# A change to a kernel

A Trainium2 kernel in Tile for eight cores. Each change is traced through the code before it is run; then its result is given, and at the end why.

## The inputs

From the reference program:

~~~python
kernel_name = 'mk_seq_postln_d1_jaxref_r4_3b8f8a'
~~~

The reference program's inputs, by name, type and shape, before any split over the cores:

~~~text
L0_attn_hidden_states: bfloat16 [8, 512, 512]
L0_attn_in_proj_w: bfloat16 [2048, 512]
L0_attn_conv_w: bfloat16 [1024, 4]
L0_attn_conv_b: bfloat16 [1024]
L0_attn_x_proj_w: bfloat16 [64, 1024]
L0_attn_dt_proj_w: bfloat16 [1024, 32]
L0_attn_dt_proj_b: bfloat16 [1024]
L0_attn_A_log: bfloat16 [1024, 16]
L0_attn_D: bfloat16 [1024]
L0_attn_out_proj_w: bfloat16 [512, 1024]
L0_ffn_gate_w: bfloat16 [8, 512]
L0_ffn_expert_w: bfloat16 [8, 512, 512]
L0_ffn_expert_b: bfloat16 [8, 512]
~~~

## The kernel

This version passes the check below.

~~~python
from concourse import mybir
import concourse.bass as bass
F32 = mybir.dt.float32
BF = mybir.dt.bfloat16
FH = mybir.dt.float16
AF = mybir.ActivationFunctionType
ALU = mybir.AluOpType
AX = ("core_a", "core_b", "hbm")
T = 128
NCH = 4
M = 8
NS = 16
NG = NCH * M * 4
NPE = 8
def input_shard_spec():
    return {
        "L0_attn_hidden_states": (AX, None, None),
        "L0_ffn_expert_w": (AX, None, None),
        "L0_attn_out_proj_w": (None, AX),
    }
def kernel(tc, ins, outs):
    nc = tc.nc
    PS = bass.MemoryType.PSUM
    g = {k.split("_", 2)[2] if k.startswith("L0_attn") or k.startswith("L0_ffn") else k: v for k, v in ins.items()}
    hid, w_in, conv_w, conv_b = g["hidden_states"], g["in_proj_w"], g["conv_w"], g["conv_b"]
    w_x, w_dt, b_dt, A_log, D_, w_o = g["x_proj_w"], g["dt_proj_w"], g["dt_proj_b"], g["A_log"], g["D"], g["out_proj_w"]
    gate_w, ew, eb = g["gate_w"], g["expert_w"], g["expert_b"]
    out = outs[0]
    groups = [list(range(8))]
    NPM = 4
    from contextlib import ExitStack
    with ExitStack() as st:
        pool = lambda name, bufs, **k: st.enter_context(tc.tile_pool(name=name, bufs=bufs, **k))
        cst = pool("cst", 1)
        stg = pool("stg", 2)
        wk = pool("wk", 2)
        wk1 = pool("wk1", 1)
        wk3 = pool("wk3", 3)
        dr = pool("dr", 2, space=bass.MemoryType.DRAM)
        pA = pool("pA", 1, space=PS)
        pB = pool("pB", 7 - 1 - NPM, space=PS)
        pY = pool("pY", 1, space=PS)
        pM = pool("pM", NPM, space=PS)
        st.enter_context(tc.manual_schedule(engines=None))
        x_sb = cst.tile([128, NCH, 512], BF, name="x_sb")
        ident = cst.tile([128, 128], BF, name="ident")
        identh = cst.tile([128, 128], FH, name="identh")
        ones = cst.tile([128, T], BF, name="ones")
        cw16 = cst.tile([128, M, 5], BF, name="cw16")
        cw = cst.tile([128, M, 5], F32, name="cw")
        smallw = wk3.tile([128, 2048], BF, name="h")
        xpn = smallw[:, 0:1024]
        dtn = smallw[:, 1024:2048].rearrange("p (m k) -> p m k", m=M)
        al = cst.tile([128, M, NS], BF, name="al")
        A32 = cst.tile([128, M, NS], F32, name="A32")
        D16 = cst.tile([128, M], BF, name="D16")
        gwn = wk3.tile([128, 512], BF, name="te")
        ebp = cst.tile([128, 512], BF, name="ebp")
        bias1 = cst.tile([128, 1], F32, name="bias1")
        g16 = cst.tile([128, 128], BF, name="g16")
        wT = cst.tile([128, 4, 2048], BF, name="wT")
        wall = cst.tile([128, 8, 5, 512], BF, name="wall")
        Dw = cst.tile([128, M, 5, 128], BF, name="Dw")
        DA = cst.tile([128, M, NPE, 128], BF, name="DA")
        DD = cst.tile([128, M, 128], BF, name="DD")
        xpT = cst.tile([128, M, 128], BF, name="xpT")
        dtT = cst.tile([128, 1024], BF, name="dtT")
        gwT = cst.tile([128, 4, 128], BF, name="gwT")
        hl = cst.tile([128, M, NS], BF, name="hl")
        NDA = 8
        dAb = [cst.tile([128, 4, T], F32, name=f"dA{i}") for i in range(NDA)]
        py4 = pY.tile([128, 4, T], F32, name="py4")
        wxs = stg.tile([128, 8, 512], BF, name="stg")
        wzs = stg.tile([128, 8, 512], BF, name="stg")
        nc.sync.dma_start(out=x_sb[:, 0, :], in_=hid[0, 0:128, :])
        def ld_wx(i):
            nc.sync.dma_start(out=wxs[:, 2 * i:2 * i + 2, :], in_=w_in[256 * i:256 * i + 256, :].rearrange("(m p) k -> p m k", p=128))
        for i in range(4):
            ld_wx(i)
        nc.scalar.dma_start(out=cw16[:, :, 0:4], in_=conv_w[:, :].rearrange("(m p) k -> p m k", p=128))
        nc.scalar.dma_start(out=cw16[:, :, 4:5], in_=conv_b[:].rearrange("(m p o) -> p m o", p=128, o=1))
        nc.scalar.dma_start(out=al[:], in_=A_log[:, :].rearrange("(m p) n -> p m n", p=128))
        nc.gpsimd.memset(ident[:], 1.0)
        nc.gpsimd.affine_select(out=ident[:], in_=ident[:], pattern=[[-1, 128]], compare_op=ALU.is_equal, fill=0.0, base=0, channel_multiplier=1)
        nc.gpsimd.memset(bias1[:], 1.0)
        nc.gpsimd.affine_select(out=bias1[:], in_=bias1[:], pattern=[[0, 1]], compare_op=ALU.is_equal, fill=0.0, base=-32, channel_multiplier=1)
        nc.vector.memset(smallw[:], 0.0)
        nc.vector.memset(ones[:], 1.0)
        nc.vector.memset(gwn[:], 0.0)
        nc.vector.memset(ebp[:], 0.0)
        nc.vector.memset(g16[:], 0.0)
        for i in range(NDA):
            nc.vector.memset(dAb[i][:, :, 0:1], 0.0)
        nc.sync.dma_start(out=xpn[0:32, :], in_=w_x[0:32, :])
        nc.sync.dma_start(out=xpn[64:80, :], in_=w_x[48:64, :])
        nc.sync.dma_start(out=xpn[96:112, :], in_=w_x[32:48, :])
        nc.sync.dma_start(out=dtn[:, :, 0:32], in_=w_dt[:, :].rearrange("(m p) k -> p m k", p=128))
        nc.sync.dma_start(out=dtn[:, :, 32:33], in_=b_dt[:].rearrange("(m p o) -> p m o", p=128, o=1))
        for i in range(2):
            nc.sync.dma_start(out=wzs[:, 4 * i:4 * i + 4, :], in_=w_in[1024 + 512 * i:1536 + 512 * i, :].rearrange("(m p) k -> p m k", p=128))
        nc.sync.dma_start(out=D16[:], in_=D_[:].rearrange("(m p) -> p m", p=128))
        nc.sync.dma_start(out=x_sb[:, 1:4, :], in_=hid[0, 128:512, :].rearrange("(c p) k -> p c k", p=128))
        nc.sync.dma_start(out=gwn[0:8, :], in_=gate_w[:, :])
        alt = [0]
        only = {"p": None}
        def pmt(dt=F32, shape=(4, 128)):
            if only["p"]:
                p, nm = only["p"]
                return p.tile([128, *shape], dt, name=nm)
            if wide[0]:
                alt[0] = (alt[0] + 1) % 7
                p, nm = [(pM, "pm"), (pB, "pb"), (pM, "pm"), (pA, "pa"), (pM, "pm"), (pB, "pb"), (pM, "pm")][alt[0]]
                return p.tile([128, *shape], dt, name=nm)
            return pM.tile([128, *shape], dt, name="pm")
        wide = [True]
        def acopy(d, s):
            nc.scalar.copy(d, s)
        def vcopy(d, s):
            nc.vector.tensor_copy(d, s)
        def transpose4(dst, srcs, ev, dt=BF):
            p = pmt(dt)
            for j, s in enumerate(srcs):
                nc.tensor.transpose(p[:, j, :], s, (ident if dt == BF else identh)[:])
            ev(dst, p[:])
        def load_exp_ln(sid=6):
            nc.scalar.add_instruction(mybir.InstLoadActFuncSet(name=nc.get_next_instruction_name(), act_func_set_id=sid, engine=mybir.EngineType.Activation))
        def prep_w(half, m, ev):
            src = wzs if half else wxs
            mm = half * 8 + m
            transpose4(wT[:, :, mm * 128:(mm + 1) * 128], [src[:, m, kt * 128:(kt + 1) * 128] for kt in range(4)], ev)
        def prep_Dw(hf):
            for m, k in [(m, k) for m in range(hf * 4, hf * 4 + 4) for k in range(4)] + [(m, 4) for m in range(hf * 4, hf * 4 + 4)]:
                if True:
                    nc.vector.tensor_scalar(out=Dw[:, m, k, :], in0=ident[:], scalar1=cw[:, m, k:k + 1], scalar2=None, op0=ALU.mult)
        def prep_Dw_p(hf):
            sl = slice(hf * 4, hf * 4 + 4)
            nc.gpsimd.tensor_tensor(out=Dw[:, sl], in0=ident[:].unsqueeze(1).unsqueeze(1).to_broadcast([128, 4, 5, 128]),
                                    in1=cw16[:, sl].unsqueeze(3).to_broadcast([128, 4, 5, 128]), op=ALU.mult)
        def prep_xpT(hf, ev):
            transpose4(xpT[:, hf * 4:hf * 4 + 4, :], [xpn[:, (hf * 4 + j) * 128:(hf * 4 + j + 1) * 128] for j in range(4)], ev)
        def prep_dtT(hf, ev):
            transpose4(dtT[:, hf * 512:(hf + 1) * 512].rearrange("p (j d) -> p j d", j=4), [dtn[:, hf * 4 + j, :] for j in range(4)], ev)
        def prep_DA_v(m):
            for i in range(NPE):
                n = i + 4 * (i // 4)
                nc.vector.tensor_scalar(out=DA[:, m, i, :], in0=ident[:], scalar1=A32[:, m, n:n + 1], scalar2=None, op0=ALU.mult)
        def prep_DA_p(m):
            for i in range(2):
                nc.gpsimd.tensor_tensor(out=DA[:, m, 4 * i:4 * i + 4, :], in0=ident[:].unsqueeze(1).to_broadcast([128, 4, 128]),
                                        in1=A32[:, m, 8 * i:8 * i + 4].unsqueeze(2).to_broadcast([128, 4, 128]), op=ALU.mult)
        def prep_DD():
            nc.gpsimd.tensor_tensor(out=DD[:], in0=ident[:].unsqueeze(1).to_broadcast([128, M, 128]),
                                    in1=D16[:].unsqueeze(2).to_broadcast([128, M, 128]), op=ALU.mult)
        own = {}
        def own_load():
            own["n"] = stg.tile([128, 8, 512], BF, name="stg")
            nc.sync.dma_start(out=own["n"][:, 0:4, :], in_=ew[0].rearrange("(a p) k -> p a k", p=128))
            nc.sync.dma_start(out=own["n"][:, 4, :].rearrange("p (a k) -> p a k", a=4), in_=w_o[:, :].rearrange("(a p) k -> p a k", p=128))
            nc.sync.dma_start(out=ebp[0:8, :], in_=eb[:, :])
            own["t"] = stg.tile([128, 8, 512], BF, name="stg")
        def own_T(i):
            n, t = own["n"], own["t"]
            if i < 4:
                srcs = [n[:, a, i * 128:(i + 1) * 128] for a in range(4)]
            else:
                srcs = [n[:, 4, a * 128:(a + 1) * 128] for a in range(4)]
            transpose4(t[:, i, :].rearrange("p (a o) -> p a o", a=4), srcs, vcopy)
        def own_send():
            with tc.collective(replica_groups=groups, shared_outs=[wall[:]], sems=1) as cc:
                (recv,) = cc.sems
                inc = cc.remote_dma_broadcast_einops(wall[:], own["t"][:, 0:5, :], remote_sem=recv, repeat="R p a f -> S p R a f")
                cc.wait_inc(recv, inc, acquire=[wall[:]])
        def prep_gate():
            transpose4(gwT[:], [gwn[:, kt * 128:(kt + 1) * 128] for kt in range(4)], acopy)
        S = [dict() for _ in range(NCH)]
        def pro_xT(c):
            s = S[c]
            s["xT"] = wk.tile([128, 4, T], BF, name="xT")
            transpose4(s["xT"][:], [x_sb[:, c, kt * 128:(kt + 1) * 128] for kt in range(4)], acopy)
            s["xin"] = wk.tile([128, M, 3 + T], FH, name="xin")
            if c == 0:
                nc.gpsimd.memset(s["xin"][:, :, 0:3], 0.0)
            else:
                nc.gpsimd.tensor_copy(s["xin"][:, :, 0:3], S[c - 1]["xin"][:, :, T:T + 3])
        def mm_w(c, p, j, m):
            for kt in range(4):
                nc.tensor.matmul(p[:, j, :], wT[:, kt, m * 128:(m + 1) * 128], S[c]["xT"][:, kt, :], start=(kt == 0), stop=(kt == 3))
        def pro_in(c, i, ev=acopy):
            s = S[c]
            hf, j = i // 4, i % 4
            if j == 0:
                s["pin"] = pmt()
            mm_w(c, s["pin"], j, i)
            if j == 3:
                ev(s["xin"][:, hf * 4:hf * 4 + 4, 3:3 + T], s["pin"][:])
        def pro_conv(c, m):
            s = S[c]
            hf, j = m // 4, m % 4
            if j == 0:
                s["pc", hf] = pmt()
            p = s["pc", hf]
            for k in range(4):
                nc.tensor.matmul(p[:, j, :], Dw[:, m, k, :], s["xin"][:, m, k:k + T], start=(k == 0), stop=False)
            nc.tensor.matmul(p[:, j, :], Dw[:, m, 4, :], ones[:], start=False, stop=True)
        def pro_z(c, i):
            s = S[c]
            hf, j = i // 4, i % 4
            if j == 0:
                s["pz", hf] = pmt()
            mm_w(c, s["pz", hf], j, 8 + i)
            if i == 0:
                s["sz"] = wk.tile([128, M, T], FH, name="sz")
            if j == 3:
                acopy(s["sz"][:, hf * 4:hf * 4 + 4, :], s["pz", hf][:])
        def silu_x(c, hf):
            s = S[c]
            if hf == 0:
                s["xc"] = wk.tile([128, M, T], FH, name="xc")
            nc.scalar.activation(s["xc"][:, hf * 4:hf * 4 + 4, :], s["pc", hf][:], AF.Silu)
        def silu_z(c):
            sz = S[c]["sz"]
            nc.scalar.activation(sz[:], sz[:], AF.Silu)
        def pro_silu(c):
            silu_x(c, 0)
            silu_x(c, 1)
            silu_z(c)
            load_exp_ln()
        def pro_xp(c):
            s = S[c]
            xc = s["xc"]
            p = pmt(F32, (512,))
            s["pxp"] = p
            for m in range(M):
                nc.tensor.matmul(p[:, 0:T], xpT[:, m, :], xc[:, m, :], start=(m == 0), stop=(m == M - 1))
        def pro_xp2(c):
            s = S[c]
            xc, p = s["xc"], s["pxp"]
            for m in range(M):
                nc.tensor.matmul(p[:, T:T + NS], xc[:, m, :], xpT[:, m, 96:112], start=(m == 0), stop=(m == M - 1))
            s["dtC"] = wk.tile([128, T], BF, name="dtC")
            s["BT"] = wk.tile([128, NS], F32, name="BT")
            if c == 0:
                nc.vector.tensor_scalar(out=s["dtC"][:], in0=p[:, 0:T], scalar1=bias1[:], scalar2=None, op0=ALU.add)
                nc.vector.tensor_copy(s["BT"][:], p[:, T:T + NS])
            else:
                nc.scalar.activation(s["dtC"][:], p[:, 0:T], AF.Identity, bias=bias1[:])
                nc.scalar.copy(s["BT"][:], p[:, T:T + NS])
            cd = dr.tile([NS, T], BF, name="cd")
            nc.sync.dma_start(out=cd[:], in_=s["dtC"][64:80, :])
            s["Cb"] = wk.tile([128, NS, T], BF, name="Cb")
            nc.sync.dma_start(out=s["Cb"][:], in_=cd[:].partition_broadcast(128))
        def pro_Bd(c, q):
            s = S[c]
            if q == 0:
                s["Bd"] = wk.tile([128, NS, T], BF, name="Bd")
            if c == 0:
                for n in range(4 * q, 4 * q + 4):
                    nc.vector.tensor_scalar(out=s["Bd"][:, n, :], in0=ident[:], scalar1=s["BT"][:, n:n + 1], scalar2=None, op0=ALU.mult)
            else:
                nc.gpsimd.tensor_tensor(out=s["Bd"][:, 4 * q:4 * q + 4, :], in0=ident[:].unsqueeze(1).to_broadcast([128, 4, 128]),
                                        in1=s["BT"][:, 4 * q:4 * q + 4].unsqueeze(2).to_broadcast([128, 4, 128]), op=ALU.mult)
        def pro_dt(c, hf):
            s = S[c]
            if hf == 0:
                s["dl"] = wk.tile([128, M, T], BF, name="dl")
            p = pmt()
            for j in range(4):
                m = hf * 4 + j
                nc.tensor.matmul(p[:, j, :], dtT[:, m * 128:(m + 1) * 128], s["dtC"][:], start=True, stop=True)
            a = wk.tile([128, 4, T], F32, name="spa")
            nc.scalar.activation(a[:], p[:], AF.Abs)
            nc.scalar.activation(a[:], a[:], AF.Exp, scale=-1.0)
            nc.scalar.activation(a[:], a[:], AF.Ln, bias=1.0)
            s["spp", hf] = (p, a)
        def pro_sp(c, hf):
            s = S[c]
            p, a = s["spp", hf]
            sl = slice(hf * 4, hf * 4 + 4)
            nc.vector.scalar_tensor_tensor(out=s["dl"][:, sl, :], in0=p[:], scalar=0.0, in1=a[:], op0=ALU.max, op1=ALU.add)
            u = wk.tile([128, 4, T], BF, name="u")
            nc.vector.tensor_tensor(out=u[:], in0=s["dl"][:, sl, :], in1=s["xc"][:, sl, :], op=ALU.mult)
            s["u", hf] = u
            if hf == 1:
                s["uready"] = True
        def pro_u(c, hf):
            s = S[c]
            if hf == 0:
                s["uT"] = wk.tile([128, 1024], BF, name="uT")
            transpose4(s["uT"][:, hf * 512:(hf + 1) * 512].rearrange("p (j d) -> p j d", j=4), [s["u", hf][:, j, :] for j in range(4)], acopy)
        def pro_da0(c):
            s = S[c]
            e = wk1.tile([128, M, NS], F32, name="e0")
            nc.gpsimd.tensor_tensor(out=e[:], in0=A32[:], in1=s["dl"][:, :, 0:1].to_broadcast([128, M, NS]), op=ALU.mult)
            s["e0"] = e
        def pro_da0b(c):
            s = S[c]
            e = s["e0"]
            s["da0"] = wk1.tile([128, M, NS], F32, name="da0")
            nc.scalar.activation(s["da0"][:], e[:], AF.Exp)
        gt = {}
        def on_pe(G):
            return G % 2 == 0
        def g_pa(G):
            c, m, q = G // 32, (G // 4) % 8, G % 4
            s = S[c]
            pa = pA.tile([128, 4, T], F32, name="pa")
            for j in range(4):
                nc.tensor.matmul(pa[:, j, :], DA[:, m, 2 * q + j, :], s["dl"][:, m, :], start=True, stop=True)
            s["pa", m, q] = pa
        def g_exp(G):
            c, m, q = G // 32, (G // 4) % 8, G % 4
            dA = dAb[G % NDA]
            if on_pe(G):
                nc.scalar.activation(dA[:, :, 1:], S[c]["pa", m, q][:, :, 1:], AF.Exp)
            else:
                for j in range(4):
                    n = 4 * q + j
                    nc.scalar.activation(dA[:, j, 1:], S[c]["dl"][:, m, 1:], AF.Exp, scale=A32[:, m, n:n + 1])
        def g_pb(G):
            c, m, q = G // 32, (G // 4) % 8, G % 4
            s = S[c]
            pb = pB.tile([128, 4, T], F32, name="pb")
            nc.tensor.matmul(pb[:].rearrange("p a t -> p (a t)"), s["uT"][:, m * 128:(m + 1) * 128],
                             s["Bd"][:, 4 * q:4 * q + 4, :].rearrange("p a t -> p (a t)"), start=True, stop=(c == 0))
            if c > 0:
                nc.tensor.matmul(pb[:, :, 0], ident[:], gt[c, m][:, 4 * q:4 * q + 4], start=False, stop=True)
            s["pb", m, q] = pb
        def g_gt(c, m):
            if 0 < c < NCH:
                gt[c, m] = wk3.tile([128, NS], BF, name="gt")
                nc.gpsimd.tensor_tensor(out=gt[c, m][:], in0=S[c]["da0"][:, m, :], in1=hl[:, m, :], op=ALU.mult)
        def g_scan(G):
            c, m, q = G // 32, (G // 4) % 8, G % 4
            s = S[c]
            if q == 0:
                s["h", m] = wk3.tile([128, NS, T], BF, name="h")
            nc.vector.tensor_tensor_scan(s["h", m][:, 4 * q:4 * q + 4, :].rearrange("p a t -> p (a t)"),
                                         dAb[G % NDA][:].rearrange("p a t -> p (a t)"), s["pb", m, q][:].rearrange("p a t -> p (a t)"),
                                         0.0, ALU.mult, ALU.add)
        def g_prod(G):
            c, m, q = G // 32, (G // 4) % 8, G % 4
            s = S[c]
            h = s["h", m]
            if G >= NG - 2:
                if G == NG - 2:
                    s["pr", m, 3] = wk3.tile([128, 8, T], BF, name="pr")
                eng, sl = (nc.gpsimd, slice(0, 4)) if G == NG - 2 else (nc.vector, slice(4, 8))
                eng.tensor_tensor(out=s["pr", m, 3][:, sl, :], in0=h[:, 4 * q:4 * q + 4, :], in1=s["Cb"][:, 4 * q:4 * q + 4, :], op=ALU.mult)
                return
            pr = wk3.tile([128, 8, T], BF, name="pr")
            k = 4 * (q - 1)
            nc.gpsimd.tensor_tensor(out=pr[:], in0=h[:, k:k + 8, :], in1=s["Cb"][:, k:k + 8, :], op=ALU.mult)
            s["pr", m, q] = pr
            if q == 3 and c + 1 < NCH:
                nc.gpsimd.tensor_copy(hl[:, m, :], h[:, :, T - 1])
        def g_py(G, half):
            c, m, q = G // 32, (G // 4) % 8, G % 4
            s = S[c]
            py = py4[:, m % 4, :]
            if q == 1 and half == 0:
                nc.tensor.matmul(py, DD[:, m, :], s["xc"][:, m, :], start=True, stop=False)
            for j in range(4 * half, 4 * half + 4):
                nc.tensor.matmul(py, ident[:], s["pr", m, q][:, j, :], start=False, stop=(q == 3 and j == 7))
        def g_gate(c, m):
            s = S[c]
            if m == 0:
                s["yg"] = wk.tile([128, M, T], BF, name="yg")
            nc.vector.tensor_tensor(out=s["yg"][:, m, :], in0=py4[:, m % 4, :], in1=s["sz"][:, m, :], op=ALU.mult)
        def ln_stats(src, eps=1e-5):
            st6 = wk1.tile([128, 6], F32, name="st6")
            mv = wk1.tile([128, 2], F32, name="mv")
            rs = wk.tile([128, 2], F32, name="rs")
            ve = wk.tile([128, 2], F32, name="ve")
            nc.vector.bn_stats(st6[:], src)
            nc.vector.bn_aggr(mv[:], st6[:])
            nc.vector.tensor_scalar(out=ve[:, 0:1], in0=mv[:, 1:2], scalar1=eps, scalar2=None, op0=ALU.add)
            nc.vector.tensor_scalar(out=ve[:, 1:2], in0=mv[:, 0:1], scalar1=-1.0, scalar2=None, op0=ALU.mult)
            return rs, ve
        def ln_apply(dst, src, rsve):
            rs, ve = rsve
            nc.scalar.activation(rs[:, 0:1], ve[:, 0:1], AF.Ln)
            nc.scalar.activation(rs[:, 0:1], rs[:, 0:1], AF.Exp, scale=-0.5)
            nc.scalar.activation(rs[:, 1:2], ve[:, 1:2], AF.Copy, scale=rs[:, 0:1])
            nc.scalar.activation(dst, src, AF.Identity, bias=rs[:, 1:2], scale=rs[:, 0:1])
        def epi_out(c, i):
            s = S[c]
            if i == 0:
                s["po"] = pmt(F32, (512,)) if c < NCH - 1 else pB.tile([128, 512], F32, name="pb")
                nc.tensor.matmul(s["po"][:], ident[:], x_sb[:, c, :], start=True, stop=False)
            for m in ((0, 1), (2, 3, 4), (5, 6, 7), (2, 3, 4, 5), (6,), (7,))[i]:
                nc.tensor.matmul(s["po"][:], s["yg"][:, m, :], wall[:, m, 4, :], start=False, stop=(m == M - 1))
        def epi_ln1(c):
            s = S[c]
            s["rs1"] = ln_stats(s["po"][:])
        def epi_ln1b(c):
            s = S[c]
            s["x1"] = wk1.tile([128, 512], FH, name="x1")
            ln_apply(s["x1"][:], s["po"][:], s["rs1"])
        def epi_x1T(c):
            s = S[c]
            s["x1T"] = wk1.tile([128, 4, T], FH, name="x1T")
            transpose4(s["x1T"][:], [s["x1"][:, kt * 128:(kt + 1) * 128] for kt in range(4)], acopy, FH)
        def epi_gate1(c):
            s = S[c]
            p = pmt(F32, (512,))
            for kt in range(4):
                nc.tensor.matmul(p[:, 0:8], s["x1T"][:, kt, :], gwT[:, kt, 0:8], start=(kt == 0), stop=(kt == 3))
            s["plg"] = p
        def epi_gate1b(c):
            s = S[c]
            p = s["plg"]
            lg = wk1.tile([128, 8], F32, name="lg")
            nc.vector.tensor_copy(lg[:], p[:, 0:8])
            t8 = wk1.tile([128, 8], F32, name="t8")
            nc.vector.max(t8[:], lg[:])
            nm = wk1.tile([128, 1], F32, name="nm")
            nc.vector.tensor_scalar(out=nm[:], in0=t8[:, 0:1], scalar1=-1.0, scalar2=None, op0=ALU.mult)
            e8 = wk1.tile([128, 8], F32, name="e8")
            s["gate"] = (lg, t8, e8, nm)
        def epi_gate1c(c):
            lg, t8, e8, nm = S[c]["gate"]
            nc.scalar.activation(e8[:], lg[:], AF.Exp, bias=nm[:])
        def epi_gate2(c):
            s = S[c]
            lg, t8, e8, nm = s["gate"]
            ge = wk.tile([128, 8], F32, name="ge")
            sm = wk1.tile([128, 1], F32, name="sm")
            nc.vector.scalar_tensor_tensor(out=ge[:], in0=lg[:], scalar=t8[:, 1:2], in1=e8[:], op0=ALU.is_ge, op1=ALU.mult, accum_out=sm[:])
            nc.vector.reciprocal(sm[:], sm[:])
            nc.vector.tensor_scalar(out=ge[:], in0=ge[:], scalar1=sm[:], scalar2=None, op0=ALU.mult)
            s["ge"] = ge
            nc.vector.tensor_copy(g16[:, 0:8], ge[:])
        def epi_gate3(c):
            s = S[c]
            pt = pmt(BF)
            nc.tensor.transpose(pt[:, 0, :], g16[:], ident[:])
            s["gT"] = wk1.tile([128, 128], BF, name="gT")
            nc.scalar.copy(s["gT"][:], pt[:, 0, :])
        def epi_moe_mm(c, e, half=None):
            s = S[c]
            if half != 1:
                s["pe", e] = pmt(F32, (512,))
            for kt in (range(4) if half is None else range(2 * half, 2 * half + 2)):
                nc.tensor.matmul(s["pe", e][:], s["x1T"][:, kt, :], wall[:, e, kt, :], start=(kt == 0), stop=(kt == 3))
        def epi_moe_ev(c, e):
            s = S[c]
            if e in DVE_E:
                if e == 1:
                    s["acc"] = wk1.tile([128, 512], FH, name="acc")
                nc.vector.scalar_tensor_tensor(out=s["acc"][:], in0=s["pe", e][:], scalar=s["ge"][:, e:e + 1],
                                               in1=(s["x1"] if e == 1 else s["acc"])[:], op0=ALU.mult, op1=ALU.add)
            else:
                te = wk3.tile([128, 512], BF, name="te")
                nc.scalar.activation(te[:], s["pe", e][:], AF.Copy, scale=s["ge"][:, e:e + 1])
                s["te", e] = te
        def epi_moe_pf(c, alone=False):
            s = S[c]
            s["pf"] = pmt(F32, (512,))
            nc.tensor.matmul(s["pf"][:], s["gT"][:], ebp[:], start=True, stop=alone)
        def epi_moe_acc(c, e):
            s = S[c]
            if e == 7:
                nc.tensor.matmul(s["pf"][:], identh[:], s["acc"][:], start=False, stop=True)
            elif e not in DVE_E:
                nc.tensor.matmul(s["pf"][:], ident[:], s["te", e][:], start=False, stop=False)
        def epi_fin(c):
            s = S[c]
            s["rs2"] = ln_stats(s["pf"][:])
        def epi_finb(c):
            s = S[c]
            rs = s["rs2"]
            s["res"] = wk1.tile([128, 512], BF, name="res")
            ln_apply(s["res"][:], s["pf"][:], rs)
        def epi_send(c):
            s = S[c]
            ev = stg.tile([128, 8, 512], BF, name="stg")
            with tc.collective(replica_groups=groups, shared_outs=[ev[:]], sems=1) as cc:
                (recv,) = cc.sems
                inc = cc.remote_dma_broadcast_einops(ev[:], s["res"][:], remote_sem=recv, repeat="R p f -> S p R f")
                cc.wait_inc(recv, inc, acquire=[ev[:]])
            s["ev"] = ev
        def epi_store(c):
            nc.sync.dma_start(out=out[:, c * 128:(c + 1) * 128, :].rearrange("r p f -> p r f"), in_=S[c]["ev"][:])
        def U(cost, gap, f, *a, act=0.0, ps=0, need=0, tag=None, after=()):
            def run():
                f(*a)
            run.nm = getattr(f, '__name__', '') + str(a)
            run.head = False
            ch = a[0] if a else 0
            run.act, run.ps, run.need, run.tag, run.after = act, ps, max(need, ps), tag and (ch, tag), [((ch, t), lag) for t, lag in after]
            return (cost, gap, run)
        def four(i, act=0.43):
            return dict(ps={0: 1, 3: -1}.get(i % 4, 0), act=act if i % 4 == 3 else 0.0)
        def pro_phase1(c):
            L = [U(264, 0, pro_xT, c, act=0.43, need=1)]
            L += [U(264, 2 if i == 0 else 0, pro_in, c, i, **four(i)) for i in range(8)]
            L += [U(330, 0, pro_conv, c, i, ps=int(i % 4 == 0)) for i in range(4)]
            L += [U(264, 0, pro_z, c, i, **four(i)) for i in range(8)]
            L += [U(330, 0, pro_conv, c, i, ps=int(i % 4 == 0)) for i in range(4, 8)]
            return L
        def pro_phase2(c):
            A = [U(528, 2, pro_xp, c, ps=1), U(528, 0, pro_xp2, c, act=0.3, ps=-1), U(264, 2, pro_dt, c, 0, act=1.4, ps=1), U(264, 0, pro_dt, c, 1, act=1.4, ps=1),
                 U(0, 3, pro_sp, c, 0, ps=-1), U(0, 0, pro_sp, c, 1, ps=-1), U(0, 0, pro_da0, c), U(0, 3, pro_da0b, c, act=0.2)]
            B = [U(0, 0, pro_Bd, c, 0), U(264, 1, pro_u, c, 0, act=0.43, need=1), U(0, 0, pro_Bd, c, 1), U(264, 0, pro_u, c, 1, act=0.43, need=1),
                 U(0, 0, pro_Bd, c, 2), U(0, 0, pro_Bd, c, 3)]
            return A, B
        def weave(A, B):
            out_ = []
            na, nb = len(A), len(B)
            ib = 0
            for ia, a in enumerate(A):
                out_.append(a)
                while ib * na < (ia + 1) * nb and ib < nb:
                    out_.append(B[ib])
                    ib += 1
            return out_ + B[ib:]
        def epi_units(c):
            def ev(e):
                return U(0, 0, epi_moe_ev, c, e, act=0.0 if e in DVE_E else 0.52, ps=-1, tag=f"ev{e}", after=((f"mm{e}", 1), ("g2", 1)))
            def mm(e):
                return [U(530, 0, epi_moe_mm, c, e, 0, ps=1, after=(("xt", 0),)), U(530, 0, epi_moe_mm, c, e, 1, tag=f"mm{e}")]
            L = [U(800, 0, epi_out, c, 0, ps=1), U(800, 0, epi_out, c, 1), U(800, 0, epi_out, c, 2, tag="o"),
                 U(0, 0, epi_ln1, c, tag="ls", after=(("o", 1),)), U(0, 0, epi_ln1b, c, act=0.95, ps=-1, tag="ln", after=(("ls", 1),)),
                 U(264, 0, epi_x1T, c, act=0.43, need=1, tag="xt", after=(("ln", 0),)),
                 U(100, 0, epi_gate1, c, ps=1, tag="g1", after=(("xt", 0),)), *mm(0),
                 U(0, 0, epi_gate1b, c, ps=-1, tag="g1b", after=(("g1", 1),)), *mm(1),
                 U(0, 0, epi_gate1c, c, act=0.2, tag="g1c", after=(("g1b", 1),)), U(0, 0, epi_gate2, c, tag="g2", after=(("g1c", 0.5),)),
                 U(60, 0, epi_gate3, c, act=0.15, need=1, tag="g3", after=(("g2", 1),)), U(264, 0, epi_moe_pf, c, ps=1, after=(("g3", 0.2),))]
            for e in range(8):
                L.append(ev(e))
                if e + 2 < 8:
                    L += mm(e + 2)
                if e > 0 and (e - 1) not in DVE_E:
                    L.append(U(264, 0, epi_moe_acc, c, e - 1, after=((f"ev{e-1}", 0),)))
            L += [U(264, 0, epi_moe_acc, c, 7, tag="acc", after=(("ev7", 1),)), U(0, 0, epi_fin, c, tag="fs", after=(("acc", 1),)), U(0, 0, epi_finb, c, act=0.95, ps=-1, tag="fin", after=(("fs", 1),)),
                  U(0, 0, epi_send, c, tag="send", after=(("fin", 1),)), U(0, 0, epi_store, c, after=(("send", 4),))]
            for i in range(7):
                L[i][2].head = True
            return L
        def pro_list(c):
            L = []
            P1 = pro_phase1(c + 1) if c + 1 < NCH else []
            if c == 0:
                pw = [U(264, 0, prep_w, 1, m, vcopy, need=1) for m in range(8)]
                L += [U(264, 0, pro_dt, 0, 1, act=1.4, ps=1), P1.pop(0)] + pw[0:3] + [U(0, 1, pro_sp, 0, 1, ps=-1), U(264, 1, pro_u, 0, 1, act=0.43, need=1)]
                L += pw[3:]
                L += [U(264, 1 if i == 0 else 0, pro_z, 0, i, **four(i)) for i in range(8)] + P1[0:8]
                P1 = P1[8:]
                L.append(U(0, "hole3", lambda: [silu_z(0), load_exp_ln(), S[0].update(zdone=True)]))
                L.append(U(0, 0, own_load))
            if c + 1 == NCH:
                return L
            A, B = pro_phase2(c + 1)
            if c > 0:
                P1 = P1[:13] + [U(0, "s8", lambda: None)] + P1[13:]
            L += P1 + [U(0, "hole4", pro_silu, c + 1, ps=-2)]
            L += A + (B if c > 0 else weave(B, [U(264, 0, own_T, i, need=1) for i in range(5)] + [U(264, 0, prep_gate, act=0.43, need=1)] + [U(0, 0, own_send)]))
            return L
        DVE_E = (1, 4, 7)
        ASC = 0.78
        DBG = True
        load_exp_ln()
        pro_xT(0)
        nc.vector.tensor_copy(cw[:, :, 0:4], cw16[:, :, 0:4])
        for m in range(4):
            prep_w(0, m, acopy if m != 3 else vcopy)
            if m == 0:
                for mm, k in [(mm, k) for mm in range(4) for k in range(4)]:
                    nc.vector.tensor_scalar(out=Dw[:, mm, k, :], in0=ident[:], scalar1=cw[:, mm, k:k + 1], scalar2=None, op0=ALU.mult)
        prep_Dw_p(1)
        for i in range(2):
            pro_in(0, i)
        for m in range(4, 6):
            prep_w(0, m, vcopy if m == 4 else acopy)
        for i in range(2, 4):
            pro_in(0, i)
        nc.vector.tensor_copy(cw[:, :, 4:5], cw16[:, :, 4:5])
        for mm in range(4):
            nc.vector.tensor_scalar(out=Dw[:, mm, 4, :], in0=ident[:], scalar1=cw[:, mm, 4:5], scalar2=None, op0=ALU.mult)
        nc.scalar.activation(A32[:], al[:], AF.Exp)
        load_exp_ln(18)
        for m in range(6, 8):
            prep_w(0, m, vcopy)
        nc.vector.tensor_scalar(out=A32[:], in0=A32[:], scalar1=-1.0, scalar2=None, op0=ALU.mult)
        for m in range(2, 4):
            prep_DA_p(m)
        prep_DD()
        for i in range(4, 6):
            pro_in(0, i)
        for i in range(2):
            pro_conv(0, i)
        for i in range(6, 8):
            pro_in(0, i, vcopy)
        for i in range(2, 4):
            pro_conv(0, i)
        silu_x(0, 0)
        prep_xpT(0, vcopy)
        prep_xpT(1, vcopy)
        for i in range(4, 8):
            pro_conv(0, i)
        silu_x(0, 1)
        load_exp_ln()
        prep_dtT(0, vcopy)
        prep_dtT(1, vcopy)
        prep_DA_v(0)
        pro_xp(0)
        pro_xp2(0)
        pro_dt(0, 0)
        for q in range(4):
            pro_Bd(0, q)
        pro_sp(0, 0)
        g_pa(0)
        pro_u(0, 0)
        prep_DA_v(1)
        for m in range(4, 8):
            prep_DA_p(m)
        nc.gpsimd.tensor_copy(identh[:], ident[:])
        wide[0] = False
        LE = NDA - 2
        CMAX = 1000.0
        BUD = [700.0, 750.0, 750.0, 800.0]
        npa = 0
        exp_done = {-1: 0.0, -2: 0.0}
        act_free = 0.0
        for n in range(2):
            g_exp(n)
            exp_done[n] = 0.0
            npa += 1
        g_pb(0)
        PYL = 4
        GDL = 2
        pq, eq, gates = [], [], []
        psum = [0]
        rel = []
        res = {}
        stt = {"p": [9, 0.0], "e": [9, 0.0]}
        done = {"p": 0.0, "e": 0.0}
        def ready(q, key, k, force):
            cost, gap, f = q[0]
            if psum[0] + f.need + sum(t > G for t in rel) > NPM:
                return False
            if gap == "s8":
                return k >= 6
            if isinstance(gap, str):
                return force or npa - G >= 5
            if force:
                return True
            if any(G < res.get(t, 1e9) + lag for t, lag in f.after):
                return False
            if stt[key][0] < min(gap, 3) or (gap and G < stt[key][1] - 0.3):
                return False
            return f.act < 0.9 or npa - G >= 4
        def emit(q, key, k):
            nonlocal act_free
            cost, gap, f = q.pop(0)
            f()
            hole = int(gap[4:]) if isinstance(gap, str) and gap[0] == "h" else 0
            if DBG:
                print('DBG', key, G // 32, k, npa - G, round(act_free - G, 2), f.nm, psum[0], round(credit, 0))
            act_free = max(act_free, G) + ASC * (hole + f.act)
            psum[0] += f.ps
            rel[:] = [t for t in rel if t > G]
            if f.act or hole:
                for _ in range(max(-f.ps, 1 if f.need > f.ps == 0 else 0)):
                    rel.append(act_free)
            done[key] += cost
            if f.tag:
                res[f.tag] = act_free if f.act else G
            stt[key][0] = 0
            if hole or f.act:
                stt[key][1] = act_free
            elif gap:
                stt[key][1] = 0.0
            return cost
        credit = 0.0
        sq = []
        for G in range(NG):
            k = G % 32
            c = G // 32
            if k == 0 and G < NG:
                assert not pq, len(pq)
                pq = pro_list(c)
                stt["p"] = [9, 0.0]
                done["p"] = 0.0
            if k == 6 and 0 < c < NCH:
                eq += epi_units(c - 1)
            P = G - PYL - 2 - GDL
            if P >= 0 and P % 4 == 3:
                gates.append((P // 32, (P // 4) % 8))
            while gates and (gates[0][0] > 0 or S[0].get("zdone")):
                g_gate(*gates.pop(0))
            if G + 1 < NG:
                g_pb(G + 1)
            emitted = 0
            while npa < NG and npa <= G + LE and emitted < 2 and (npa < 32 or "uready" in S[npa // 32]):
                if on_pe(npa):
                    if exp_done.get(npa - 2, 0.0) > G + 0.5 and npa > G + 1:
                        break
                    g_pa(npa)
                g_exp(npa)
                act_free = max(act_free, G) + ASC * (0.45 if on_pe(npa) else 1.1)
                exp_done[npa] = act_free
                npa += 1
                emitted += 1
            if G < NG:
                g_scan(G)
                if G % 4 == 3 and G + 5 < NG and G >= 27:
                    g_gt((G + 5) // 32, ((G + 5) // 4) % 8)
                if G % 2 == 1 or G == NG - 2:
                    g_prod(G)
            for half in range(2):
                P = G - PYL - half
                if P >= 0 and P % 2 == 1 and P < NG:
                    g_py(P, half)
            for key in stt:
                stt[key][0] += 1
            credit = min(credit + BUD[c] + (100.0 if k < 16 and 0 < c < 3 else 0.0), CMAX)
            force = k >= 26
            while eq and eq[0][2].nm.startswith(("epi_send", "epi_store")):
                sq.append(eq.pop(0))
            if sq and ready(sq, "e", k, False):
                emit(sq, "e", k)
            while pq or eq:
                first = "e" if eq and eq[0][2].head and ready(eq, "e", k, False) or not pq else "p"
                pick = None
                for key in (first, "e" if first == "p" else "p"):
                    q = pq if key == "p" else eq
                    if key == "e" and q and q[0][2].need and not ready(q, key, k, False):
                        for i in range(1, min(4, len(q))):
                            if q[i][2].nm.startswith("epi_moe_ev") and ready(q[i:], key, k, False):
                                q.insert(0, q.pop(i))
                                break
                    fo = force and key == "p"
                    if q and ready(q, key, k, fo) and (fo or q[0][0] == 0 or credit >= q[0][0] / 2):
                        pick = key
                        break
                if pick is None:
                    break
                credit -= emit(pq if pick == "p" else eq, pick, k)
            if k == 31:
                print("DBG", c, len(eq), credit)
        c = NCH - 1
        s = S[c]
        g_py(NG - 5, 1)
        g_py(NG - 3, 0)
        g_py(NG - 3, 1)
        g_gate(c, 6)
        rest = sq + eq
        while any(u[2].nm.startswith(("epi_moe_pf", "epi_gate", "epi_x1T", "epi_ln1")) for u in rest):
            rest.pop(0)[2]()
        def run(kind, n=99, e=None):
            i = 0
            while i < len(rest) and n > 0:
                if rest[i][2].nm.startswith(kind):
                    rest.pop(i)[2]()
                    n -= 1
                else:
                    i += 1
        epi_out(c, 0)
        epi_out(c, 3)
        g_py(NG - 1, 0)
        epi_out(c, 4)
        g_py(NG - 1, 1)
        g_gate(c, 7)
        epi_out(c, 5)
        epi_ln1(c)
        have = sum(u[2].nm.startswith("epi_moe_ev") for u in rest) - (sum(u[2].nm.startswith("epi_moe_mm") for u in rest) + 1) // 2
        first = 2 * (3 - have) - sum(u[2].nm.startswith("epi_moe_mm") for u in rest) % 2
        run("epi_moe_mm", first)
        epi_ln1b(c)
        while any(u[2].nm.startswith("epi_moe_mm") for u in rest):
            run("epi_moe_ev", 1)
            run("epi_moe_mm", 2)
        only["p"] = pA, "pa"
        epi_x1T(c)
        epi_gate1(c)
        only["p"] = pB, "pb"
        epi_moe_mm(c, 0)
        epi_gate1b(c)
        epi_gate1c(c)
        epi_moe_mm(c, 1)
        epi_gate2(c)
        only["p"] = None
        run("epi_moe_ev")
        run("epi_moe_acc")
        only["p"] = pA, "pa"
        epi_gate3(c)
        x7 = wk3.tile([128, 512], BF, name="te")
        nc.vector.tensor_scalar(out=x7[:], in0=s["x1"][:], scalar1=s["ge"][:, 7:8], scalar2=None, op0=ALU.mult)
        epi_moe_ev(c, 0)
        epi_moe_ev(c, 1)
        run("epi_fin", 1)
        only["p"] = None
        epi_moe_mm(c, 2)
        epi_moe_pf(c)
        epi_moe_mm(c, 3)
        run("epi_finb")
        x7T = wk3.tile([128, 8, T], BF, name="pr")
        only["p"] = pA, "pa"
        transpose4(x7T[:, 0:4, :], [x7[:, kt * 128:(kt + 1) * 128] for kt in range(4)], acopy)
        only["p"] = None
        for e in range(2, 7):
            if e + 2 < 7:
                epi_moe_mm(c, e + 2)
            epi_moe_ev(c, e)
            if e > 2:
                epi_moe_acc(c, e - 1)
            else:
                epi_moe_acc(c, 0)
                run("epi_send")
        nc.tensor.matmul(s["pf"][:], identh[:], s["acc"][:], start=False, stop=False)
        epi_moe_acc(c, 6)
        for kt in range(4):
            nc.tensor.matmul(s["pf"][:], x7T[:, kt, :], wall[:, 7, kt, :], start=False, stop=(kt == 3))
        run("epi_store")
        epi_fin(c)
        epi_finb(c)
        epi_send(c)
        epi_store(c)
        assert not rest, [u[2].nm for u in rest]
~~~

## The check

Each version is built for the chip and then run in the instruction-level simulator with its race detector on. The run must end, and the outputs must be finite and agree with the reference within bounds. A version can fail by a data race, a semaphore race, a deadlock, NaN or inf, wrong values, a read of memory that it has not written, or a refusal by the build. The simulator fills memory that was never written with NaN and refuses most reads of bytes that still belong to an earlier tile. Tile gives a tile its slot at its first write; tiles of one tag take their slots in the order in which the code first writes them, while other ready work may be reordered; a deadlock over slots is found when the kernel is built. The race detector takes semaphore waits and drains, with what follows from them, as order. Queue order serves between TensorE's matmuls and transposes, except in the row-tile case below; on another engine it does not order a compute instruction's write after an earlier compute instruction's read, whatever the distance. It also counts as data races, when nothing orders them, two engines on one PSUM bank and 32-partition quadrant, reads included; two matmuls from different row tiles of one tiling mode into one bank and quadrant; and two Pool instructions in which different Q7 cores both read or both write the same 16 partitions, the cores being counted from each operand's start partition. A wait on an engine's compute instruction covers its earlier compute instructions. Most reads of SBUF or PSUM bytes last written under another tensor's name are refused, padding included.

## Change 1, to the kernel above

~~~diff
--- before.py
+++ after.py
@@ -224,6 +224,9 @@
             silu_x(c, 0)
             silu_x(c, 1)
             silu_z(c)
+            if c == 1:
+                silu_z(0)
+                S[0]["zdone"] = G
             load_exp_ln()
         def pro_xp(c):
             s = S[c]
@@ -385,9 +388,9 @@
         def epi_out(c, i):
             s = S[c]
             if i == 0:
-                s["po"] = pmt(F32, (512,)) if c < NCH - 1 else pB.tile([128, 512], F32, name="pb")
+                s["po"] = pmt(F32, (512,)) if c < NCH - 1 else pA.tile([128, 512], F32, name="pa")
                 nc.tensor.matmul(s["po"][:], ident[:], x_sb[:, c, :], start=True, stop=False)
-            for m in ((0, 1), (2, 3, 4), (5, 6, 7), (2, 3, 4, 5), (6,), (7,))[i]:
+            for m in ((0, 1), (2, 3, 4), (5, 6, 7), (5,), (6,), (7,))[i]:
                 nc.tensor.matmul(s["po"][:], s["yg"][:, m, :], wall[:, m, 4, :], start=False, stop=(m == M - 1))
         def epi_ln1(c):
             s = S[c]
@@ -444,11 +447,11 @@
                 nc.tensor.matmul(s["pe", e][:], s["x1T"][:, kt, :], wall[:, e, kt, :], start=(kt == 0), stop=(kt == 3))
         def epi_moe_ev(c, e):
             s = S[c]
-            if e in DVE_E:
-                if e == 1:
+            if e in DVE_E[c]:
+                if e == DVE_E[c][0]:
                     s["acc"] = wk1.tile([128, 512], FH, name="acc")
                 nc.vector.scalar_tensor_tensor(out=s["acc"][:], in0=s["pe", e][:], scalar=s["ge"][:, e:e + 1],
-                                               in1=(s["x1"] if e == 1 else s["acc"])[:], op0=ALU.mult, op1=ALU.add)
+                                               in1=(s["x1"] if e == DVE_E[c][0] else s["acc"])[:], op0=ALU.mult, op1=ALU.add)
             else:
                 te = wk3.tile([128, 512], BF, name="te")
                 nc.scalar.activation(te[:], s["pe", e][:], AF.Copy, scale=s["ge"][:, e:e + 1])
@@ -461,7 +464,7 @@
             s = S[c]
             if e == 7:
                 nc.tensor.matmul(s["pf"][:], identh[:], s["acc"][:], start=False, stop=True)
-            elif e not in DVE_E:
+            elif e not in DVE_E[c]:
                 nc.tensor.matmul(s["pf"][:], ident[:], s["te", e][:], start=False, stop=False)
         def epi_fin(c):
             s = S[c]
@@ -516,7 +519,7 @@
             return out_ + B[ib:]
         def epi_units(c):
             def ev(e):
-                return U(0, 0, epi_moe_ev, c, e, act=0.0 if e in DVE_E else 0.52, ps=-1, tag=f"ev{e}", after=((f"mm{e}", 1), ("g2", 1)))
+                return U(0, 0, epi_moe_ev, c, e, act=0.0 if e in DVE_E[c] else 0.52, ps=-1, tag=f"ev{e}", after=((f"mm{e}", 1), ("g2", 1)))
             def mm(e):
                 return [U(530, 0, epi_moe_mm, c, e, 0, ps=1, after=(("xt", 0),)), U(530, 0, epi_moe_mm, c, e, 1, tag=f"mm{e}")]
             L = [U(800, 0, epi_out, c, 0, ps=1), U(800, 0, epi_out, c, 1), U(800, 0, epi_out, c, 2, tag="o"),
@@ -530,7 +533,7 @@
                 L.append(ev(e))
                 if e + 2 < 8:
                     L += mm(e + 2)
-                if e > 0 and (e - 1) not in DVE_E:
+                if e > 0 and (e - 1) not in DVE_E[c]:
                     L.append(U(264, 0, epi_moe_acc, c, e - 1, after=((f"ev{e-1}", 0),)))
             L += [U(264, 0, epi_moe_acc, c, 7, tag="acc", after=(("ev7", 1),)), U(0, 0, epi_fin, c, tag="fs", after=(("acc", 1),)), U(0, 0, epi_finb, c, act=0.95, ps=-1, tag="fin", after=(("fs", 1),)),
                   U(0, 0, epi_send, c, tag="send", after=(("fin", 1),)), U(0, 0, epi_store, c, after=(("send", 4),))]
@@ -546,17 +549,15 @@
                 L += pw[3:]
                 L += [U(264, 1 if i == 0 else 0, pro_z, 0, i, **four(i)) for i in range(8)] + P1[0:8]
                 P1 = P1[8:]
-                L.append(U(0, "hole3", lambda: [silu_z(0), load_exp_ln(), S[0].update(zdone=True)]))
-                L.append(U(0, 0, own_load))
             if c + 1 == NCH:
                 return L
             A, B = pro_phase2(c + 1)
             if c > 0:
                 P1 = P1[:13] + [U(0, "s8", lambda: None)] + P1[13:]
-            L += P1 + [U(0, "hole4", pro_silu, c + 1, ps=-2)]
+            L += P1 + [U(0, "hole5" if c == 0 else "hole4", pro_silu, c + 1, ps=-2)] + ([U(0, 0, own_load)] if c == 0 else [])
             L += A + (B if c > 0 else weave(B, [U(264, 0, own_T, i, need=1) for i in range(5)] + [U(264, 0, prep_gate, act=0.43, need=1)] + [U(0, 0, own_send)]))
             return L
-        DVE_E = (1, 4, 7)
+        DVE_E = {0: (1, 4, 7), 1: (1, 7), 2: (1, 7), 3: (1, 4, 7)}
         ASC = 0.78
         DBG = True
         load_exp_ln()
@@ -618,7 +619,7 @@
         wide[0] = False
         LE = NDA - 2
         CMAX = 1000.0
-        BUD = [700.0, 750.0, 750.0, 800.0]
+        BUD = [1000.0, 750.0, 750.0, 800.0]
         npa = 0
         exp_done = {-1: 0.0, -2: 0.0}
         act_free = 0.0
@@ -687,7 +688,7 @@
             P = G - PYL - 2 - GDL
             if P >= 0 and P % 4 == 3:
                 gates.append((P // 32, (P // 4) % 8))
-            while gates and (gates[0][0] > 0 or S[0].get("zdone")):
+            while gates and (gates[0][0] > 0 or G >= S[0].get("zdone", 99) + 3):
                 g_gate(*gates.pop(0))
             if G + 1 < NG:
                 g_pb(G + 1)
@@ -714,6 +715,8 @@
                     g_py(P, half)
             for key in stt:
                 stt[key][0] += 1
+            if G in (NG - 6, NG - 3):
+                epi_out(c, int(G == NG - 3))
             credit = min(credit + BUD[c] + (100.0 if k < 16 and 0 < c < 3 else 0.0), CMAX)
             force = k >= 26
             while eq and eq[0][2].nm.startswith(("epi_send", "epi_store")):
@@ -756,11 +759,14 @@
                     n -= 1
                 else:
                     i += 1
-        epi_out(c, 0)
+        def run_acc():
+            left = {u[2].nm[-2] for u in rest if u[2].nm.startswith("epi_moe_ev")}
+            while rest and any(u[2].nm.startswith("epi_moe_acc") for u in rest) and next(u[2].nm[-2] for u in rest if u[2].nm.startswith("epi_moe_acc")) not in left:
+                run("epi_moe_acc", 1)
         epi_out(c, 3)
         g_py(NG - 1, 0)
+        g_py(NG - 1, 1)
         epi_out(c, 4)
-        g_py(NG - 1, 1)
         g_gate(c, 7)
         epi_out(c, 5)
         epi_ln1(c)
@@ -771,6 +777,7 @@
         while any(u[2].nm.startswith("epi_moe_mm") for u in rest):
             run("epi_moe_ev", 1)
             run("epi_moe_mm", 2)
+            run_acc()
         only["p"] = pA, "pa"
         epi_x1T(c)
         epi_gate1(c)
~~~

### Trace

1. Hunks in the diff's order.
- `pro_silu`: for `c == 1` it also runs `silu_z(0)` (in place on `sz` of chunk 0) and stores `zdone = G`.
- `epi_out`: the last chunk's `po` moves from pool `pB` to `pA` (tag `pa`, one buffer, one bank); index 3 becomes `(5,)`.
- `epi_moe_ev`, `epi_moe_acc`, `epi_units`: `DVE_E` becomes a dict by chunk; expert 4 of chunks 1 and 2 goes through ScalarE and a `te` tile.
- `pro_list`: the `hole3` unit is removed, `own_load` moves behind `pro_silu(1)`, and its hole becomes 5.
- `BUD[0]` goes from 700 to 1000.
- Gates of chunk 0 wait for `G >= zdone + 3`.
- `epi_out(c, 0)` and `epi_out(c, 1)` are emitted at G = 122 and 125.
- Tail: `run_acc` is added, `epi_out(c, 0)` is gone, and `g_py(NG - 1, 1)` moves up.

2. Gate delay against `py4`. `py = py4[:, m % 4, :]` has four regions. Head m=4 starts with `start=True` at P=17, half 0, which is G=21. `g_gate(0, 0)` reads the same region and is emitted above `g_py` in an iteration. Question: is it emitted by G=21, so that `zdone` ≤ 18? If not, the product of head 4 replaces that of head 0 and the values are wrong.

3. The scheduler by hand for chunk 0, with credit capped at 1000.
- G=0: `pro_dt`, `pro_xT`, two `prep_w`; credit -56, `act_free` 2.64.
- G=1: third `prep_w`; `pro_sp` has gap 1 and `stt` 0, so it stops.
- G=2: 2 < 2.636 - 0.3, still held. G=3: `pro_sp`. G=4: `pro_u` and three `prep_w`. G=5: the last two.
- G=6: held, since 6 < 6.598 - 0.3. G=7 and 8: `pro_z(0, 0..7)`. G=9: held by gap 2.
- G=10 and 11: `pro_in(1, 0..7)`. G=12: conv 0 to 2. G=13: conv 3, z0, z1. G=14: z2 to z5. G=15: z6, z7, conv 4.
- G=16: conv 5, 6, 7; credit 10; then `pro_silu(1)` costs 0 and needs `npa - G >= 5`; `npa` is 23, so 7.
Thus `zdone` = 16 and the queue opens at G=19. Heads 0, 1 and 2 (queued at 11, 15, 19) are gated there, before G=21. Head 1's region is reused at G=25. The suspicion closes with two iterations to spare.

4. `silu_z(0)` runs after every `pro_z(0, i)` (G=8), so `sz` is written under its own name; it is traced before the gates at G=19, and Tile orders the two. `sz` has two buffers: chunks 0 and 1 hold them, as before.

5. `own_load` now follows `pro_silu(1)`. It takes the third and fourth `stg` tiles, over `wxs` and `wzs`. Their last readers are `prep_w(0, 7)` in the prologue and `prep_w(1, 7)` at G=5. The `own_T` units and `own_send` still sit behind it, in the weave. It is emitted at G=16.

6. Does chunk 0's list drain before `assert not pq`? With the hole of 5, `act_free` is 20.4, so `pro_xp(1)` (gap 2) waits until G=21. `pro_dt(1, 0)` and `pro_dt(1, 1)` go at G=23; `pro_sp` has gap 3 and waits. At G=26 `force` drops gaps and credit; only the PSUM count remains. After the two `pro_sp` it is 0, and two `pro_u` plus `prep_gate` add at most three `rel` entries, under `NPM` 4. The list empties. `uready` is set there, so group 32 is allowed from G=27, and `g_pb(32)` comes at G=31.

7. `po` in `pA`. Question: could a `g_pa` be traced after `epi_out(3, 0)` at G=122? It would need the one `pa` slot while `po` waits for yg 7, which waits for scan 127 behind that exponent: a deadlock. The last PE group is 126, allowed from G=120 by `npa <= G + LE`, if `exp_done[124]` ≤ G + 0.5.

8. Chunk 3 has no `pq`, only chunk 2's epilogue from G=102. This assumes that chunk 1's epilogue has finished; its work fits the budgets, with about 3000 to spare.
- G=102 to 104: `epi_out` 0, 1, 2. G=106: `epi_ln1b`. G=108: `epi_x1T`. G=109: gate1, mm0. G=113: gate2. G=114: ev0, ev1; G=115: pf.
- G=116: mm2 complete; group 122 exponent done at about 116.35. G=117: ev2. G=118: group 124, `exp_done` 118.6. G=119: ev3.
- G=120: 118.6 ≤ 120.5, so `g_pa(126)` is emitted; 127 follows at G=121.
The extra ScalarE unit `ev4` lands at G=120, behind it. So `po` is first written two iterations after the last `pa`, and waits only for exponent 126, which depends on nothing later. A moderate slip would still be covered.

9. Data for `po`: gate of head m in chunk 3 is emitted at G = 96 + 4m + 3 + 8: heads 0 and 1 at 107 and 111, head 4 at 123, head 5 at 127. Index 0 at 122 reads heads 0, 1; index 1 at 125 reads 2, 3, 4; index 3 in the tail reads 5; then 6 after `g_gate(c, 6)`, and 7 after `g_gate(c, 7)`. Each head is added once, with `stop` on 7. The group owns its bank, so no other `start` clears its bits; the Trainium skill's PSUM page limits that clear to one bank and its written quadrants.

10. Later `pA` users: `epi_x1T(c)`, `epi_gate1`, `epi_gate3` and the x7 transposes all follow `epi_ln1b(c)`, the last reader of `po`. `only["p"] = pA` is set after it. No cycle. The two `pB` tiles for mm 0 and 1 need only scans finished.

11. The `te` ring, three buffers. Chunks 1 and 2 now write te for 0, 2, 3, 4, 5, 6. The list puts acc(e-1) after ev(e) and mm(e+2). The look-ahead reaches index 3, so from `[mm, mm, acc(e-1), ev(e+1)]` it pulls one ev; three tiles are then outstanding, and the next ev lies at index 6. Three fit. `acc` for `(1, 7)`: ev1 seeds it from `x1`, ev7 adds, acc 7 adds it to `pf`; every expert is counted once.

12. `run_acc`: names read `epi_moe_ev(2, 4)`, so `nm[-2]` is the expert digit, for acc as well. It runs the first acc only when its ev is no longer pending. List order keeps acc 7, with `stop`, last.

13. By step 8's count chunk 2 reaches acc 7 at G=125 and `epi_fin` at 126. `epi_finb` at 127 needs `npa - G >= 4`, has 1, and stays in `rest`. In the tail `run("epi_fin", 1)` matches `epi_finb` by prefix and runs it early; its stats exist, and `run("epi_finb")` then finds nothing. Send and store follow, so `assert not rest` holds. If `epi_fin` were still there, both run in order.

14. The swap of `g_py(NG - 1, 1)` and `epi_out(c, 4)` touches different banks, `py4` and `po`; `g_gate(c, 7)` still follows the last product.

15. Weighing: no fault met. The riskiest places are `py4` reuse, closed by `zdone` = 16 and gates at 19 before G=21, and the `pA` slot, closed by `g_pa(126)` at G=120 before `epi_out` at 122. The remaining doubt is drift in the hand-run schedule. The forecast is that the version passes.

Verdict before the run: it passes the check (chance of passing: 88 in 100).

### Result

The version passed the check.

## Why change 1 passed

A near version deadlocked:

~~~text
concourse.bass_interp.DeadlockException: Deadlock detected!
Tile te_3553 (needed by I-3554, InstActivation from kernel.py::457) is waiting for a slot of tag 'te' (without tag= or offset=, a tile's tag is its name) of pool 'wk3' (bufs=3); all of that tag's slots are held by te_3462, te_3539, te_3546.
Tile pm_3555 (needed by I-3556, InstMatmult from kernel.py::447) is waiting for a slot of tag 'pm' (without tag= or offset=, a tile's tag is its name) of pool 'pM' (bufs=4); all of that tag's slots are held by pm_3476, pm_3529, pm_3541, pm_3548.
If the tiles on a line above must be live at the same time, raise bufs= for their tag or give some of them another tag.
[cut]
~~~

From that version to this one:

~~~diff
--- before.py
+++ after.py
@@ -620,5 +620,5 @@
         LE = NDA - 2
         CMAX = 1000.0
-        BUD = [850.0, 750.0, 750.0, 800.0]
+        BUD = [1000.0, 750.0, 750.0, 800.0]
         npa = 0
         exp_done = {-1: 0.0, -2: 0.0}
@@ -760,4 +760,8 @@
                 else:
                     i += 1
+        def run_acc():
+            left = {u[2].nm[-2] for u in rest if u[2].nm.startswith("epi_moe_ev")}
+            while rest and any(u[2].nm.startswith("epi_moe_acc") for u in rest) and next(u[2].nm[-2] for u in rest if u[2].nm.startswith("epi_moe_acc")) not in left:
+                run("epi_moe_acc", 1)
         epi_out(c, 3)
         g_py(NG - 1, 0)
@@ -774,4 +778,5 @@
             run("epi_moe_ev", 1)
             run("epi_moe_mm", 2)
+            run_acc()
         only["p"] = pA, "pa"
         epi_x1T(c)
~~~

The place most likely to break is the `te` ring, `wk3` with three buffers. With expert 4 of chunks 1 and 2 moved to ScalarE, each of those chunks writes six `te` tiles, for 0, 2, 3, 4, 5 and 6. A slot returns only after `epi_moe_acc` has read its tile.

The near version's tail loop ran `run("epi_moe_ev", 1)` and `run("epi_moe_mm", 2)` and left every accumulation for `run("epi_moe_acc")` after the loop. Its message shows the effect: a `te` tile needed by an InstActivation waits while three others hold all slots, and a `pm` tile needed by a matmul waits on four held ones. Line 457 is the activation of `epi_moe_ev`, and the numbers repeat every seven (te 3539, 3546, 3553; pm 3541, 3548, 3555): one te with its activation, then one pm with four matmuls, as that loop writes them. The activation needs a fourth te tile while the accumulations of the other three are not yet written, so its slot could come only from an accumulation written later; its PSUM input then stays held too. `manual_schedule` over all engines keeps each engine's written order, and on TensorE those accumulations stand behind the matmul that waits for a `pm` slot, so this cannot resolve.

Here `run_acc()` inside the loop runs, in list order, the accumulations whose ev is no longer pending, so slots return before the next `te`. The raised `BUD[0]`, 1000.0 against 850.0, gives chunk 0 more credit; its share in the cure has no run of its own. The condition `G >= S[0].get("zdone", 99) + 3` only delays the gates; reuse of `py4` stays right because the delayed gate of head 0 still precedes head 4's first matmul, which has `start=True`.

On a chip. No chip run of this version is shown, and a pass in the simulator leaves that open.

The trace in hindsight. Step 11 checked the ring in the main loop and step 12 the list order of `run_acc`; neither counted the ring's tiles in the tail loop, where the near version deadlocked. Step 13 guessed that the tail holds almost nothing: "By step 8's count chunk 2 reaches acc 7 at G=125". Step 8 itself rests on "This assumes that chunk 1's epilogue has finished", a hand-run schedule. The near version's leftover `te` work shows that such a tail can hold several ev units. How much was left here is not printed.



The pass settles the doubts over `py4`, the `pA` slot and the final assertion.

To carry over. When a change sends more results through a small tile ring, follow the hand-written tail as well as the main loop: each slot's last reader must not depend on the tile that needs that slot, nor stand, in an engine's fixed written order, behind work that waits for it.
